# A change to a kernel

A Trainium2 kernel in raw Bass. Each change is traced through the code before it is run; then its result is given, and at the end why.

## The inputs

The reference program's inputs, by name, type and shape:

~~~text
L0_attn_x: float32 [1, 2048, 128]
L0_attn_Wq: float32 [128, 128]
L0_attn_bq: float32 [128]
L0_attn_Wk: float32 [128, 128]
L0_attn_bk: float32 [128]
L0_attn_Wv: float32 [128, 128]
L0_attn_bv: float32 [128]
L0_attn_q_conv: float32 [128, 4]
L0_attn_k_conv: float32 [128, 4]
L0_attn_v_conv: float32 [128, 4]
L0_attn_Wa: float32 [128, 16]
L0_attn_ba: float32 [16]
L0_attn_Wb: float32 [128, 16]
L0_attn_bb: float32 [16]
L0_attn_Wg: float32 [128, 128]
L0_attn_bg: float32 [128]
L0_attn_gn_scale: float32 [128]
L0_attn_gn_bias: float32 [128]
L0_attn_Wo: float32 [128, 128]
L0_attn_bo: float32 [128]
L0_ffn_Wr1: float32 [128, 64]
L0_ffn_br1: float32 [64]
L0_ffn_ln_scale: float32 [64]
L0_ffn_ln_bias: float32 [64]
L0_ffn_Wr2: float32 [64, 8]
L0_ffn_br2: float32 [8]
L0_ffn_W1: float32 [8, 128, 1024]
L0_ffn_b1: float32 [8, 1024]
L0_ffn_W2: float32 [8, 512, 128]
L0_ffn_b2: float32 [8, 128]
L1_attn_ln1_scale: float32 [128]
L1_attn_ln1_bias: float32 [128]
L1_attn_Wq: float32 [128, 16, 8]
L1_attn_bq: float32 [16, 8]
L1_attn_Wk: float32 [128, 16, 8]
L1_attn_bk: float32 [16, 8]
L1_attn_Wv: float32 [128, 16, 8]
L1_attn_bv: float32 [16, 8]
L1_attn_Wo: float32 [16, 8, 128]
L1_attn_bo: float32 [128]
L1_attn_ln2_scale: float32 [128]
L1_attn_ln2_bias: float32 [128]
L1_attn_W1: float32 [128, 512]
L1_attn_b1: float32 [512]
L1_attn_W2: float32 [512, 128]
L1_attn_b2: float32 [128]
L1_ffn_Win: float32 [128, 64]
L1_ffn_bin_: float32 [64]
L1_ffn_W1: float32 [64, 16]
L1_ffn_b1: float32 [64, 16]
L1_ffn_W2: float32 [64, 16]
L1_ffn_b2: float32 [64]
L1_ffn_Wout: float32 [64, 128]
L1_ffn_bout: float32 [128]
L2_attn_wq: float32 [128, 128]
L2_attn_wk: float32 [128, 128]
L2_attn_wv: float32 [128, 128]
L2_attn_wgq: float32 [128, 64]
L2_attn_wgk: float32 [128, 64]
L2_attn_wgv: float32 [128, 64]
L2_attn_r_out_w: float32 [64, 128]
L2_attn_gate_local_w: float32 [16, 8]
L2_attn_gate_remote_w: float32 [16, 8]
L2_attn_w_out: float32 [128, 128]
L2_ffn_W_r: float32 [128, 128]
L2_ffn_W_k: float32 [128, 128]
L2_ffn_W_v: float32 [128, 128]
L2_ffn_mu_r: float32 [128]
L2_ffn_mu_k: float32 [128]
L3_attn_Wq: float32 [128, 1024]
L3_attn_Wkv: float32 [128, 2048]
L3_attn_Wo: float32 [1024, 128]
L3_attn_bo: float32 [128]
L3_ffn_attn_nw: float32 [128]
L3_ffn_attn_nb: float32 [128]
L3_ffn_wg: float32 [128, 8]
L3_ffn_inter_w: float32 [8, 128, 512]
L3_ffn_inter_b: float32 [8, 512]
L3_ffn_output_w: float32 [8, 512, 128]
L3_ffn_output_b: float32 [8, 128]
L3_ffn_res_inter_w: float32 [128, 512]
L3_ffn_res_inter_b: float32 [512]
L3_ffn_res_output_w: float32 [512, 128]
L3_ffn_res_output_b: float32 [128]
L3_ffn_res_coef: float32 [128, 2]
~~~

## The kernel

This version passes the check below. Parts that the changes do not touch are left out, as marked.

~~~python
import math
from contextlib import ExitStack, contextmanager
import concourse.bass as bass
from concourse import mybir
F32 = mybir.dt.float32
ALU = mybir.AluOpType
ACT = mybir.ActivationFunctionType
AX = mybir.AxisListType
ds = bass.ds
P = 128
TOK = 2048
CH = 512
NCH = TOK // CH
NT = TOK // P
# ... lines 15 to 44 left out
    at, n = {}, 0
# ... lines 46 to 48 left out
        at[name] = n
        n += rows
    return at, -(-n // P)
def constants(nc, m, inp, alloc, x_dram):
    at, tiles = row_of_vectors()
    m.at = at
    m.ident = alloc("ident", [P, P])
# ... lines 56 to 63 left out
    m.col = lambda name, i=0, n=P: m.cols[0:n, at[name] + i:at[name] + i + 1]
    with ExitStack() as own:
        rows = own.enter_context(sbuf(nc, "vector_rows", [P, tiles, P]))
        turned = own.enter_context(psum(nc, "vectors_turned", [P, tiles, CH]))
        with stage(nc, "rows_zeroed", "ones_set", "shaped", "rows_loaded", "vectors_turned", "cols_ready",
# ... lines 69 to 71 left out
            def _(pool):
# ... lines 73 to 79 left out
                pool.affine_select(out=m.pick[:].rearrange("p e (h d) -> p e h d", d=HD),
                                   in_=m.pick[:].rearrange("p e (h d) -> p e h d", d=HD),
                                   compare_op=ALU.is_equal, fill=0.0, base=0,
# ... lines 83 to 92 left out
                pool.affine_select(out=m.hdiv[:], in_=m.hdiv[:], compare_op=ALU.is_ge, fill=0.0, base=31,
                                   pattern=[[32, 4]], channel_multiplier=-1).then_inc(shaped, 1)
            def load(eng, names):
                for name in names:
                    tile, r = divmod(at[name], P)
# ... lines 98 to 114 left out
            def _(dve):
# ... lines 116 to 122 left out
                dve.tensor_reduce(m.eye8[:], m.ident[:].rearrange("p (h e) -> p e h", e=HD),
                                  AX.X, ALU.max).then_inc(cols_ready, 1)
            @block.tensor
            def _(pe):
                pe.wait_ge(shaped, 6)
                pe.wait_ge(rows_loaded, 16 * len(VECTORS))
                for t in range(tiles):
                    pe.transpose(turned[:, t, 0:P], rows[:, t, :], m.ident[:]).then_inc(vectors_turned, 1)
def turn_in(nc, m):
    with ExitStack() as own:
        ps = own.enter_context(psum(nc, "x_turned", [P, NCH, CH]))
        with stage(nc, "x_turned", "xT_ready") as (block, x_turned, xT_ready):
            @block.tensor
            def _(pe):
                for n in range(NT):
                    c, k = divmod(n, CH // P)
                    pe.transpose(ps[:, c, k * P:(k + 1) * P], m.xn[:, n * P:(n + 1) * P], m.ident[:]).then_inc(x_turned, 1)
# ... lines 140 to 144 left out
def turn_out(nc, m, out_dram):
    with ExitStack() as own:
        xtm = own.enter_context(sbuf(nc, "y_token_major", [P, NT, P]))
        ps = own.enter_context(psum(nc, "y_turned", [P, NCH, CH]))
        with stage(nc, "y_turned", "y_copied", "y_stored") as (block, y_turned, y_copied, y_stored):
            @block.tensor
            def _(pe):
                for n in range(NT):
                    c, k = divmod(n, CH // P)
                    pe.transpose(ps[:, c, k * P:(k + 1) * P], m.x[:, n * P:(n + 1) * P], m.ident[:]).then_inc(y_turned, 1)
# ... lines 155 to 237 left out
    sb = lambda name, shape: own.enter_context(sbuf(nc, name, shape))
# ... lines 239 to 248 left out
def l0_project(nc, m, r, w):
    with ExitStack() as own:
        sb = lambda name, shape: own.enter_context(sbuf(nc, name, shape))
# ... lines 252 to 255 left out
        ps = own.enter_context(psum(nc, "proj", [P, 2, 4, CH]))
# ... lines 257 to 260 left out
        with stage(nc, "padded", "projected", "biased", "tap", "silued", "squared", "summed", "rooted", "logged",
# ... lines 262 to 299 left out
            def _(act):
                def add_bias(i):
                    for c in range(NCH):
                        act.wait_ge(projected, i * NCH + c + 1)
                        act.activation(raw[:, i % 2, 3 + c * CH:3 + (c + 1) * CH], ps[:, i % 2, c, :], ACT.Identity,
                                       bias=m.col(QKV[i][1])).then_inc(biased, 1)
# ... lines 306 to 329 left out
        with stage(nc, "widened", "bias_turned", "bias_ready", "a_logits", "b_logits", "g_logits", "a_ready", "b_ready", "g_ready", "used") as (
# ... lines 331 to 346 left out
            def _(act):
# ... lines 348 to 353 left out
                for c in range(NCH):
                    act.wait_ge(g_logits, c + 1)
                    act.activation(r.gate[:, cs(c)], ps[:, 0, c, :], ACT.Silu, bias=m.col("L0_attn_bg")).then_inc(g_ready, 1)
# ... lines 357 to 374 left out
        sb = lambda name, shape: own.enter_context(sbuf(nc, name, shape))
# ... lines 376 to 446 left out
def l0_output(nc, m, inp, r):
    with ExitStack() as own:
        sb = lambda name, shape: own.enter_context(sbuf(nc, name, shape))
# ... lines 450 to 453 left out
        ps = own.enter_context(psum(nc, "group_sums", [P, CH]))
        po = own.enter_context(psum(nc, "out_proj", [P, NCH, CH]))
        with stage(nc, "summed", "over_heads", "std_ready", "chain", "gated", "projected", "added") as (
# ... lines 457 to 470 left out
            def _(dve):
# ... lines 472 to 485 left out
                link(dve.tensor_tensor(st[:, 6:7], st[:, 4:5], m.col("L0_attn_gn_scale"), ALU.mult))
                link(dve.tensor_scalar(r.o[:], r.o[:], st[:, 5:6], st[:, 6:7], ALU.add, ALU.mult))
                for c in range(NCH):
                    dve.scalar_tensor_tensor(out=r.o[:, cs(c)], in0=r.o[:, cs(c)], scalar=m.col("L0_attn_gn_bias"),
                                             in1=r.gate[:, cs(c)], op0=ALU.add, op1=ALU.mult).then_inc(gated, 1)
                for c in range(NCH):
                    dve.wait_ge(projected, c + 1)
                    dve.scalar_tensor_tensor(out=m.x[:, cs(c)], in0=po[:, c, :], scalar=m.col("L0_attn_bo"),
# ... lines 494 to 497 left out
def expert_weights(nc, m, h, width, w, bias, k, renormalize, wT, kept=None, post=None):
    SH = [P, NT, EXPERTS]
    SQ = [P, NT, EXPERTS, EXPERTS]
    with ExitStack() as own:
        sb = lambda name, shape: own.enter_context(sbuf(nc, name, shape))
# ... lines 503 to 509 left out
        with stage(nc, "lower_set", "lower_shaped", "logits_ready", "less_max", "exp_ready", "chain", "w_ready", "w_turned", "m_turned",
# ... lines 511 to 514 left out
            def _(pool):
                pool.memset(lower[:], 1.0).then_inc(lower_set, 1)
                pool.wait_ge(lower_set, 1)
                pool.affine_select(out=lower[:], in_=lower[:], compare_op=ALU.is_gt, fill=0.0, base=0,
                                   pattern=[[1, EXPERTS], [-1, EXPERTS]], channel_multiplier=0).then_inc(lower_shaped, 1)
            @block.tensor
            def _(pe):
# ... lines 522 to 527 left out
                for n in range(NT):
                    c, k4 = divmod(n, CH // P)
                    mm = pe.transpose(turned[0:EXPERTS, c, k4 * P:(k4 + 1) * P], p[:, n, :], m.ident[:])
                mm.then_inc(w_turned, 1)
                if kept is not None:
                    pe.wait_ge(w_copied, 1)
                    for n in range(NT):
                        c, k4 = divmod(n, CH // P)
                        mm = pe.transpose(turned[0:EXPERTS, c, k4 * P:(k4 + 1) * P], sel[:, 0, n, :], m.ident[:])
# ... lines 537 to 579 left out
def expert_sum(nc, m, src, w1, w2, halves, b1, b2, wT, scan=None):
    HT = halves * FT
    with ExitStack() as own:
        sb = lambda name, shape: own.enter_context(sbuf(nc, name, shape))
# ... lines 584 to 594 left out
        with stage(nc, "w_loaded0", "w_loaded1", "bias_ready", "up_ready", "activated", "hid_ready",
# ... lines 596 to 623 left out
            def _(pool):
                if scan:
                    pool.wait_ge(z_set, 2)
                def one(e, par, last):
# ... lines 628 to 639 left out
            def _(pe):
# ... lines 641 to 651 left out
                def one(e, par, last):
                    pe.wait_ge(loaded[par], (e - par) * 16 + 32)
                    for c in range(NCH):
# ... lines 655 to 665 left out
                        ahead = scan and not (last and c >= 2)
# ... lines 667 to 678 left out
            def _(act):
                def copy_kq(batch, half, part):
                    act.wait_ge(kq_spread, batch * 4 + part + 1)
                    k = part % 2 * 4
                    act.activation(scan.kq[:, half, part // 2, k:k + 4, :, :].rearrange("p e t j -> p (e t j)"), scan.ps[:],
# ... lines 684 to 687 left out
                def one(e, par, last):
                    act.wait_ge(bias_ready, e + 1)
                    for c in range(NCH):
# ... lines 691 to 705 left out
                        if scan and not (last and c >= 2):
# ... lines 707 to 711 left out
            def _(dve):
                def row(i, e, c):
                    dve.wait_ge(spread, i - 1 if c >= 2 else e * NCH)
                    dve.tensor_scalar(wrow[:, c % 2, :], wT[:, cs(c)], m.ident[0:EXPERTS, ds(e, 1)], None, ALU.mult)\
# ... lines 716 to 737 left out
                if not scan:
                    def plain(e, par, last):
# ... lines 740 to 757 left out
                def one(e, par, last):
# ... lines 759 to 792 left out
def layer0_router(nc, m, inp, wT, loads):
    with ExitStack() as own:
        sb = lambda name, shape: own.enter_context(sbuf(nc, name, shape))
# ... lines 796 to 800 left out
        with psum(nc, "router_up", [R, NCH, CH]) as ps, stage(nc, "up", "biased") as (block, up, biased):
# ... lines 802 to 806 left out
            def _(act):
                for c in range(NCH):
                    act.wait_ge(up, c + 1)
                    act.activation(h[:, cs(c)], ps[:, c, :], ACT.Identity, bias=m.col("L0_ffn_br1", 0, R)).then_inc(biased, 1)
        layernorm(nc, m, h, h, 1e-6, width=R, scale=m.col("L0_ffn_ln_scale", 0, R), bias=m.col("L0_ffn_ln_bias", 0, R),
# ... lines 812 to 815 left out
        sb = lambda name, shape: own.enter_context(sbuf(nc, name, shape))
# ... lines 817 to 839 left out
def layer3_experts(nc, m, inp):
    CAP = max(4, TOK // EXPERTS)
    with ExitStack() as own:
        sb = lambda name, shape: own.enter_context(sbuf(nc, name, shape))
# ... lines 844 to 849 left out
        layernorm(nc, m, m.xn, y, 1e-12, scale=m.col("L3_ffn_attn_nw"), bias=m.col("L3_ffn_attn_nb"),
# ... lines 851 to 853 left out
        with psum(nc, "coef_logits", [P, 2, CH]) as cps, psum(nc, "res_up", [P, 4, CH]) as ups, \
# ... lines 855 to 858 left out
            def _(dve):
# ... lines 860 to 866 left out
                for c in range(NCH):
                    dve.wait_ge(down, c + 1)
                    dve.scalar_tensor_tensor(out=cf[:, 0, cs(c)], in0=yps[:, c % 2, :], scalar=m.col("L3_ffn_res_output_b"),
# ... lines 870 to 892 left out
            def _(act):
# ... lines 894 to 897 left out
                for c in range(NCH):
                    if c >= 2:
                        act.wait_ge(down, c - 1)
                    for f in range(FT):
                        act.wait_ge(up, c * FT + f + 1)
                        act.activation(hid[:, c % 2, f, :], ups[:, f, :], ACT.Gelu_apprx_tanh,
                                       bias=m.col("L3_ffn_res_inter_b", f)).then_inc(hidden, 1)
        expert_sum(nc, m, y, inp["L3_ffn_inter_w"], inp["L3_ffn_output_w"], 1, "L3_ffn_inter_b", "L3_ffn_output_b", wT)
def hidden_mlp(nc, m, src, wa, wb, b1, b2, base):
    with ExitStack() as own:
        hid = own.enter_context(sbuf(nc, "mlp_hidden", [P, 2, FT, CH]))
        ups, yps = own.enter_context(psum(nc, "mlp_up", [P, 4, CH])), own.enter_context(psum(nc, "mlp_down", [P, 2, CH]))
        with stage(nc, "up", "hidden", "down", "based", "added") as (block, up, hidden, down, based, added):
# ... lines 911 to 924 left out
            def _(act):
                for c in range(NCH):
                    if c >= 2:
                        act.wait_ge(down, c - 1)
                    for f in range(FT):
                        act.wait_ge(up, c * FT + f + 1)
                        act.activation(hid[:, c % 2, f, :], ups[:, f, :], ACT.Gelu_apprx_tanh, bias=m.col(b1, f))\
                           .then_inc(hidden, 1)
            @block.gpsimd
            def _(pool):
                for c in range(NCH):
                    pool.tensor_tensor(m.x[:, cs(c)], m.x[:, cs(c)], base[:, cs(c)], ALU.add).then_inc(based, 1)
            @block.vector
            def _(dve):
                for c in range(NCH):
                    dve.wait_ge(down, c + 1)
                    dve.wait_ge(based, c + 1)
                    dve.scalar_tensor_tensor(out=m.x[:, cs(c)], in0=yps[:, c % 2, :], scalar=m.col(b2),
                                             in1=m.x[:, cs(c)], op0=ALU.add, op1=ALU.add).then_inc(added, 1)
def layer1_attention(nc, m, inp):
    KEPS = 1e-3
    with ExitStack() as own:
        sb = lambda name, shape: own.enter_context(sbuf(nc, name, shape))
# ... lines 948 to 955 left out
        layernorm(nc, m, m.xn, y, 1e-6, scale=m.col("L1_attn_ln1_scale"), bias=m.col("L1_attn_ln1_bias"), loads=loads)
# ... lines 957 to 960 left out
        with ExitStack() as inner:
# ... lines 962 to 964 left out
            with stage(nc, "kv_tokens", "q_logits", "kv_raw", "k_ready", "v_ready", "kv_sum", "ones_set", "blocks", "q_ready",
# ... lines 966 to 990 left out
                def _(act):
                    for c in range(NCH):
                        act.wait_ge(q_logits, c + 1)
                        act.activation(q[:, cs(c)], qps[:, c, :], ACT.Relu, bias=m.col("L1_attn_bq")).then_inc(q_biased, 1)
# ... lines 995 to 1016 left out
        with ExitStack() as inner:
# ... lines 1018 to 1020 left out
            with stage(nc, "num_ready", "den_ready", "logged", "inverted", "attn_ready", "projected", "res_ready", "res_biased") as (
# ... lines 1022 to 1047 left out
                def _(dve):
                    def residual(c):
                        dve.wait_ge(projected, c + 1)
                        dve.scalar_tensor_tensor(out=xres[:, cs(c)], in0=ops[:, c % 2, :], scalar=m.col("L1_attn_bo"),
# ... lines 1052 to 1060 left out
        layernorm(nc, m, xres, y, 1e-6, scale=m.col("L1_attn_ln2_scale"), bias=m.col("L1_attn_ln2_bias"),
                  loads=[(wa[:], inp["L1_attn_W1"]), (wb[:], inp["L1_attn_W2"].rearrange("(t p) n -> p t n", p=P))])
        hidden_mlp(nc, m, y, wa, wb, "L1_attn_b1", "L1_attn_b2", xres)
def layer1_ffn(nc, m, inp):
# ... lines 1065 to 1067 left out
    with ExitStack() as own:
        sb = lambda name, shape: own.enter_context(sbuf(nc, name, shape))
# ... lines 1070 to 1078 left out
        with stage(nc, "ones_set", "shaped", "scaled", "units_in", "units_ready", "spread", "hidden", "summed", "biased",
# ... lines 1080 to 1082 left out
            def _(pool):
# ... lines 1084 to 1087 left out
                pool.affine_select(out=v, in_=v, compare_op=ALU.is_equal, fill=0.0, base=0,
                                   pattern=[[-PER, UT], [-1, PER], [0, INNER]], channel_multiplier=1).then_inc(shaped, 1)
                pool.affine_select(out=unit_cols[:], in_=unit_cols[:], compare_op=ALU.is_ge, fill=0.0, base=0,
                                   pattern=[[P, UT], [-INNER, U]], channel_multiplier=1).then_inc(shaped, 1)
                pool.wait_ge(shaped, 2)
                pool.affine_select(out=unit_cols[:], in_=unit_cols[:], compare_op=ALU.is_ge, fill=0.0, base=INNER - 1,
                                   pattern=[[-P, UT], [INNER, U]], channel_multiplier=-1).then_inc(shaped, 1)
            @block.tensor
            def _(pe):
# ... lines 1097 to 1102 left out
                def add_up(k):
                    c, i = divmod(k, UT)
# ... lines 1105 to 1109 left out
                for k in range(NCH * UT):
                    c, i = divmod(k, UT)
# ... lines 1112 to 1124 left out
            def _(act):
                for k in range(NCH * UT):
                    c, i = divmod(k, UT)
# ... lines 1128 to 1130 left out
                    act.activation(hid[:, k % 2, :], hps[:, k % 2, :], ACT.Relu, bias=m.col("L1_ffn_b1", i),
                                   scale=m.col("L1_ffn_W1", i)).then_inc(hidden, 1)
            @block.vector
            def _(dve):
                dve.wait_ge(shaped, 3)
                for i in range(UT):
                    dve.tensor_scalar(unit_cols[:, i, :], unit_cols[:, i, :], m.col("L1_ffn_W2", i), None, ALU.mult)\
                       .then_inc(scaled, 1)
                for c in range(NCH):
                    dve.wait_ge(units_in, c + 1)
                    dve.tensor_scalar(s[:, cs(c)], sps[:, c % 2, :], m.col("L1_ffn_bin_", 0, U), None, ALU.add)\
                       .then_inc(units_ready, 1)
                for c in range(NCH):
                    dve.wait_ge(summed, (c + 1) * UT)
                    dve.tensor_scalar(g[:, cs(c)], gps[:, c % 2, :], m.col("L1_ffn_b2", 0, U), None, ALU.add).then_inc(biased, 1)
                for c in range(NCH):
                    dve.wait_ge(out_ready, c + 1)
                    dve.scalar_tensor_tensor(out=m.x[:, cs(c)], in0=ops[:, c % 2, :], scalar=m.col("L1_ffn_bout"),
                                             in1=m.x[:, cs(c)], op0=ALU.add, op1=ALU.add).then_inc(added, 1)
def layer2_ffn(nc, m, inp):
    with ExitStack() as own:
        sb = lambda name, shape: own.enter_context(sbuf(nc, name, shape))
# ... lines 1153 to 1159 left out
        ps = own.enter_context(psum(nc, "rk", [P, 4, CH]))
        vps = own.enter_context(psum(nc, "v", [P, 2, CH]))
        mus = ("L2_ffn_mu_r", "L2_ffn_mu_k")
        with stage(nc, "w_turned", "w_ready", "om_ready", "zeroed", "prev_ready", "first", "mixed", "r_logits", "k_logits",
# ... lines 1164 to 1167 left out
            def _(pe):
                for i in range(3):
                    pe.transpose(wps[:, i * P:(i + 1) * P], w[:, i, :], m.ident[:]).then_inc(w_turned, 1)
# ... lines 1171 to 1200 left out
            def _(dve):
                dve.wait_ge(w_turned, 3)
                dve.tensor_copy(wt[:].rearrange("p i n -> p (i n)"), wps[:, 0:3 * P]).then_inc(w_ready, 1)
                for i in range(2):
                    dve.tensor_scalar(om[:, i:i + 1], m.col(mus[i]), -1.0, 1.0, ALU.mult, ALU.add).then_inc(om_ready, 1)
# ... lines 1206 to 1208 left out
                for c in range(NCH):
                    for i in range(2):
                        dve.tensor_scalar(mix[:, i, cs(c)], prev[:, cs(c)], om[:, i:i + 1], None, ALU.mult).then_inc(first, 1)
                        dve.wait_ge(first, 2 * c + i + 1)
                        dve.scalar_tensor_tensor(out=mix[:, i, cs(c)], in0=m.xn[:, cs(c)], scalar=m.col(mus[i]),
# ... lines 1214 to 1221 left out
def l2_window(nc, m, inp, r):
    STEPS = TOK // (2 * WIN)
    KW = 2 * WIN
    with ExitStack() as own:
        sb = lambda name, shape: own.enter_context(sbuf(nc, name, shape))
        xpad = sb("x_padded", [P, WIN + TOK])
        kg = sb("k_groups", [P, 4, WIN + TOK])
        mask = sb("window_mask", [P, KW])
# ... lines 1230 to 1244 left out
        with stage(nc, "padded", "k_cut", "masks_set", "vmask_set", "q_masked", "x_copied", "v_raw", "scored",
                      "v_masked", "shifted", "maxed", "less_max", "exped", "totaled", "inverted", "p_ready",
                      "turned", "pt_ready", "out_raw", "out_picked", "local_ready") as (
                block, padded, k_cut, masks_set, vmask_set, q_masked, x_copied, v_raw, scored, v_masked, shifted,
                maxed, less_max, exped, totaled, inverted, p_ready, turned, pt_ready, out_raw, out_picked,
# ... lines 1250 to 1260 left out
            def at(t, s, off):
                return t[:, s * KW + off:s * KW + off + KW] if isinstance(s, int) else t[:, ds(s * KW + off, KW)]
            G8 = [P, 8, KW]
            @block.gpsimd
            def _(pool):
# ... lines 1266 to 1268 left out
                pool.memset(mask[:], 0.0).then_inc(masks_set, 1)
                pool.wait_ge(masks_set, 1)
                for q in range(4):
                    part = mask[q * WIN:(q + 1) * WIN, :]
                    pool.affine_select(out=part, in_=part, compare_op=ALU.is_gt, fill=NEG, base=0,
                                       pattern=[[1, KW]], channel_multiplier=-1).then_inc(masks_set, 1)
                pool.wait_ge(masks_set, 5)
                for q in range(4):
                    part = mask[q * WIN:(q + 1) * WIN, :]
                    pool.affine_select(out=part, in_=part, compare_op=ALU.is_ge, fill=NEG, base=WIN,
                                       pattern=[[-1, KW]], channel_multiplier=1).then_inc(masks_set, 1)
                pool.wait_ge(masks_set, 9)
                for b in range(2):
                    pool.tensor_copy(mask0[:, b, :], mask[:]).then_inc(masks_set, 1)
# ... lines 1283 to 1307 left out
            def _(pe):
# ... lines 1309 to 1326 left out
                def back(s, k):
# ... lines 1328 to 1332 left out
                    for i in range(4):
                        mm = pe.transpose(tps[:, par, i * P:(i + 1) * P],
                                          x[:, k, 2 * i:2 * i + 2, :].rearrange("p g j -> p (g j)"), m.ident[:])
# ... lines 1336 to 1351 left out
            def _(act):
                def exp(s, k):
                    act.wait_ge(less_max, s + 1)
                    act.activation(x[:, k], x[:, k], ACT.Exp).then_inc(exped, 1)
# ... lines 1356 to 1366 left out
            def _(dve):
# ... lines 1368 to 1378 left out
                def front(s, k):
# ... lines 1380 to 1395 left out
                    else:
                        dve.scalar_tensor_tensor(out=x[:, k], in0=sps[:, par, :].rearrange("p (g j) -> p g j", j=KW),
                                                 scalar=HD ** -0.5, in1=mask[:].unsqueeze(1).to_broadcast(G8),
# ... lines 1399 to 1401 left out
                def middle(s, k):
                    dve.wait_ge(exped, s + 1)
# ... lines 1404 to 1427 left out
def l2_latent(nc, m, inp, r):
# ... lines 1429 to 1431 left out
    with ExitStack() as own:
        sb = lambda name, shape: own.enter_context(sbuf(nc, name, shape))
# ... lines 1434 to 1449 left out
        with stage(nc, "mask_set", "pooled", "kv_raw", "blocks", "q_raw", "q_ready", "scored", "shifted", "maxed",
                      "less_max", "exped", "totaled", "inverted", "p_ready", "turned", "pt_ready", "out_raw",
                      "rem_ready") as (
                block, mask_set, pooled, kv_raw, blocks, q_raw, q_ready, scored, shifted, maxed, less_max, exped,
# ... lines 1454 to 1470 left out
            def _(pool):
                pool.memset(lmask[:], 0.0).then_inc(mask_set, 1)
                pool.wait_ge(mask_set, 1)
                for q in range(4):
                    part = lmask[q * 32:(q + 1) * 32]
                    pool.affine_select(out=part, in_=part, compare_op=ALU.is_ge, fill=NEG, base=q,
# ... lines 1477 to 1483 left out
            def _(pe):
# ... lines 1485 to 1499 left out
                def body(n, k):
# ... lines 1501 to 1509 left out
                    for i in range(4):
                        mm = pe.transpose(tps[:, par, i * P:(i + 1) * P],
                                          x[:, k, 2 * i:2 * i + 2, :].rearrange("p g j -> p (g j)"), m.ident[:])
# ... lines 1513 to 1523 left out
            def _(act):
# ... lines 1525 to 1529 left out
                def exp(n, k):
                    act.wait_ge(less_max, n + 1)
                    act.activation(x[:, k], x[:, k], ACT.Exp).then_inc(exped, 1)
# ... lines 1533 to 1548 left out
            def _(dve):
# ... lines 1550 to 1562 left out
                for i in range(4):
                    for half in range(2):
                        h = 2 * i + half
                        rows = slice(half * 64, half * 64 + 64)
# ... lines 1567 to 1580 left out
                def middle(n, k):
                    dve.wait_ge(exped, n + 1)
# ... lines 1583 to 1601 left out
def layer2_attention(nc, m, inp):
    with ExitStack() as own:
        sb = lambda name, shape: own.enter_context(sbuf(nc, name, shape))
# ... lines 1605 to 1611 left out
        with ExitStack() as inner:
            r.k = inner.enter_context(sbuf(nc, "l2_k", [P, TOK]))
            with psum(nc, "qk_proj", [P, 2, NCH, CH]) as ps, stage(nc, "q_raw", "k_raw", "q_ready", "k_ready", "gates") as (
# ... lines 1615 to 1626 left out
                def _(dve):
                    for i, name in enumerate(("L2_attn_gate_local_w", "L2_attn_gate_remote_w")):
                        dve.tensor_scalar(gate_w[:, i, :], m.head_ones[:], m.col(name), None, ALU.mult).then_inc(gates, 1)
# ... lines 1630 to 1682 left out
F16 = mybir.dt.float16
def weave(a, b, early=0.0):
    out, i = [], 0
    for j, y in enumerate(b):
        while i < len(a) and i * len(b) <= (j + early) * len(a):
            out.append(a[i])
            i += 1
        out.append(y)
    return out + a[i:]
def layer3_attention(nc, m, inp):
# ... lines 1693 to 1698 stand in the diff
    ORDER = [NT - 1 - p // 2 if p % 2 == 0 else p // 2 for p in range(NT)]
    BLOCKS = NT + 1
    hi = slice(DH, P)
    UNITS = [("q", c) for c in range(NCH)] + [("k", c) for c in range(NCH)] + [("v", i) for i in range(2)]
    UNIT_AT = {(0, 0): 0, (1, 0): 1, (1, 1): 2, (2, 0): 3, (3, 0): 4, (3, 1): 5, (4, 0): 6, (5, 0): 7, (5, 1): 8, (6, 0): 9}
    UBANK, OBANK = 6, 7
    RING = 3
    slots, slot_of = [None], {}
    for p in range(2, NT + 2):
        for half in (1, 0):
            slot_of[p, half] = len(slots)
            slots.append((p, half))
    assert len(slots) % RING == 0
    for p in range(2):
        for half in (1, 0):
            slot_of[p, half] = slot_of[NT + p, half] - len(slots)
    def banks(p, half):
        s = slot_of[p, half] % RING
        return slice(2 * s, 2 * s + 2)
    exps_of = lambda p: (1, 0) if ORDER[p] >= NT // 2 else (0,)
    exps_before = lambda p: sum(len(exps_of(x)) for x in range(p))
    NEXP = exps_before(NT)
    exps_by = lambda p, half: exps_before(p) + exps_of(p).index(half) + 1
    def place(p):
        t = ORDER[p]
        return p // 2 % 2, (0 if p % 2 == 0 else ORDER[p - 1] + 1), t + 1
    held_by = lambda p: (p - 4, p - 3) if p in (0, 2) else (p - 4,)
    def wait(eng, sem, value):
        if not isinstance(value, int) or value > 0:
            eng.wait_ge(sem, value)
    def heads(eng, prologue, head, epilogue):
        prologue(lambda per_head, k, ahead=0: per_head * (ahead - 1) + k)
        def pair(i, first, last):
            for par in range(2):
                head(lambda per_head, k, ahead=0: i * (2 * per_head) + (par + ahead) * per_head + k,
                     par, i * 2 + par, first and par == 0, last and par == 1)
# ... lines 1735 to 1744 left out
    def shift(at, par, p, n=NT):
        d = p // n
        return (lambda per_head, k, ahead=0: at(per_head, k, ahead + d)), (par if d == 0 else 1 - par), p % n
    with ExitStack() as own:
        sb = lambda name, shape, dt=F32: own.enter_context(nc.sbuf_tensor(f"{name}_{nc.next_id()}", shape, dt))
        o_all = sb("o_all", [P, NT, H * DH])
        with ExitStack() as inner:
            sb = lambda name, shape, dt=F32: inner.enter_context(nc.sbuf_tensor(f"{name}_{nc.next_id()}", shape, dt))
            wq, wk, wv = sb("w_q2", [P, 2, DH]), sb("w_k2", [P, 2, DH]), sb("w_v", [P, DH])
            qs2, kh2, kl2 = (sb(n, [P, 2, TOK], F16) for n in ("q_pair", "k_high", "k_low"))
            v2 = sb("v_pair", [P, 2, NT, VW], F16)
# ... lines 1756 to 1762 stand in the diff
            ps = inner.enter_context(psum(nc, "scores", [P, 8, CH]))
            flat = lambda x: x.rearrange("p b c -> p (b c)")
            o_pair = ps[:, OBANK, :].rearrange("p (r c) -> p r c", r=2)
            with stage(nc, "w_loaded", "const_set", "q_raw", "k_raw", "v_raw", "q_high", "q_low", "k_highs",
                       "k_lows", "v_high", "v_low", "scored", "half_maxed", "biased", "exped", "masked",
                       "p_high", "p_low", "hT0", "hT1", "hT2", "hT3", "lT0", "lT1", "lT2", "lT3",
                       "summed", "o_out", "den_set", "den_inverted", "o_summed", "o_ready") as (
                    block, w_loaded, const_set, q_raw, k_raw, v_raw, q_high, q_low, k_highs, k_lows, v_high, v_low,
                    scored, half_maxed, biased, exped, masked, p_high, p_low,
# ... lines 1772 to 1775 left out
                def turned_before(eng, turned, at, p):
                    for before in held_by(p):
                        now, _, b = shift(at, 0, before)
                        wait(eng, turned[b % 4], now(16 * PER_SLOT, turns_by(b)))
                @block.sync
                def _(sp):
# ... lines 1782 to 1786 left out
                    def turn_high(at, p):
                        buf, b0, n = place(p)
                        wait(sp, p_high, at(NT, p + 1))
                        wait(sp, summed, at(PAIRS, p // 2 + 1 - 2))
                        sp.dma_start_transpose(pTh[:, buf, b0:b0 + n, :], flat(ph[:, buf, b0:b0 + n, :]))\
                          .then_inc(high_turned[p % 4], 16)
                    def turn_low(at, p):
                        buf, b0, n = place(p)
                        wait(sp, p_low, at(NT, p + 1))
                        sp.dma_start_transpose(pTl[:, buf, b0:b0 + n, :], flat(pl[:, buf, b0:b0 + n, :]))\
# ... lines 1797 to 1801 left out
                    def head(at, par, h, first, last):
                        for p in range(NT):
                            if not first or p >= 1:
                                turn_low(*shift(at, par, p - 1)[::2])
# ... lines 1806 to 1809 left out
                    def epilogue(at):
                        turn_low(*shift(at, 0, -1)[::2])
                    heads_in_line(prologue, head, epilogue)
                @block.gpsimd
                def _(pool):
                    def finish(at, par, h, piece):
                        n = slice(piece * NT // 2, (piece + 1) * NT // 2)
                        if piece == 0:
                            wait(pool, o_out, at(PAIRS, PAIRS))
                        part = lambda a: raw[:, par, n, a:a + DH]
                        pool.tensor_tensor(part(0), part(0), part(DH), ALU.add).then_inc(o_summed, 1)
                        wait(pool, o_summed, at(2, piece + 1))
                        wait(pool, den_inverted, at(1, 1))
# ... lines 1823 to 1833 stand in the diff
                        turned_before(pool, low_turned, at, p)
# ... lines 1835 to 1849 stand in the diff
                                before, before_par, _ = shift(at, par, -1)
                                finish(before, before_par, h - 1, (p - 8) // 2)
                    def epilogue(at):
                        low(*shift(at, 0, -1)[::2])
                        for piece in range(2):
                            finish(shift(at, 0, -1)[0], 1, H - 1, piece)
                    heads(pool, prologue, head, epilogue)
                @block.tensor
                def _(pe):
                    def free(at, p, half, first):
                        slot, ahead = slot_of[p, half] - RING, 0
# ... lines 1861 to 1866 left out
                        p, half = slots[slot]
                        if first and ahead and p < NT:
                            return
                        now, _, p = shift(at, 0, p)
                        wait(pe, half_maxed, now(2 * NT, 2 * p + 2 - half, ahead))
                        if half in exps_of(p):
                            wait(pe, exped, now(NEXP, exps_by(p, half), ahead))
                    def unit_free(at, u):
# ... lines 1875 to 1879 left out
                        wait(pe, done, at(each, k + 1, ahead))
                    def project(at, u, b):
                        kind, c = UNITS[u]
                        if u == 0:
                            wait(pe, w_loaded, at(80, 80, 1))
# ... lines 1885 to 1892 left out
                                      start=True, stop=True).then_inc(done, 1)
                    def scores(at, par, p, half):
                        b = banks(p, half)
                        now, par, p = shift(at, par, p)
                        if p == 0 and half == 1:
                            wait(pe, q_low, now(NCH, NCH))
                            wait(pe, k_lows, now(NCH, NCH))
                        q = qs2[:, par, ORDER[p] * P:(ORDER[p] + 1) * P]
                        for k, start in ((kh2, True), (kl2, False)):
# ... lines 1902 to 1907 stand in the diff
                        work = products(pair)
                        mine = work[piece * len(work) // pieces:(piece + 1) * len(work) // pieces]
                        for p, part, b in mine:
                            buf, b0, n = place(p)
                            if b == 0:
                                wait(pe, (high_turned, low_turned)[part][p % 4], at(16 * PER_SLOT, turns_by(p)))
                            if (p, part, b) == work[0]:
                                wait(pe, o_out, at(PAIRS, pair))
                                if pair == 0:
                                    wait(pe, v_low, at(2, 2))
                            mm = pe.matmul(o_pair[:, p % 2, 0:VW], (pTh, pTl)[part][:, buf, b0 + b, :], v2[:, par, b, :],
                                           start=(part == 0 and b == 0), stop=(part == 1 and b == n - 1))
                        if piece == pieces - 1:
                            mm.then_inc(summed, 1)
                    def head(at, par, h, first, last):
                        for s in range(PAIRS):
                            for i in range(2):
                                for half in (1, 0):
                                    if not (last and s == PAIRS - 1):
                                        free(at, 2 * s + 2 + i, half, first)
                                        scores(at, par, 2 * s + 2 + i, half)
# ... lines 1929 to 1934 stand in the diff
                    def prologue(at):
                        for u in range(len(UNITS)):
                            if u >= 2:
                                pe.wait_ge(q_low, min(u - 1, NCH))
                                if u - 1 > NCH:
                                    pe.wait_ge(k_lows, u - 1 - NCH)
                            project(at, u, UBANK + u % 2)
# ... lines 1942 to 1947 stand in the diff
                        for pair in range(-LAG, 0):
                            now, v_par, k = shift(at, 0, pair, PAIRS)
                            add_up(now, v_par, k, 0, 1)
                    heads(pe, prologue, head, epilogue)
                @block.scalar
                def _(act):
                    def high(at, par, u, b):
                        kind, c = UNITS[u]
                        if kind == "q":
                            wait(act, q_raw, at(NCH, c + 1, 1))
                            act.activation(qs2[:, par, cs(c)], ps[:, b, :], ACT.Copy, scale=SCALE).then_inc(q_high, 1)
                        elif kind == "k":
                            wait(act, k_raw, at(NCH, c + 1, 1))
                            act.activation(kh2[:, par, cs(c)], ps[:, b, :], ACT.Copy).then_inc(k_highs, 1)
                        else:
                            wait(act, v_raw, at(2, c + 1, 1))
                            act.activation(v2[:, par, 8 * c:8 * c + 8, 0:DH],
                                           ps[:, b, :].rearrange("p (n d) -> p n d", d=DH), ACT.Copy).then_inc(v_high, 1)
# ... lines 1966 to 1971 stand in the diff
                            act.activation(flat(p32[:, buf, b0 + first:b0 + first + w, :]),
                                           flat(ps[:, banks(p, half), :])[:, 0:w * P], ACT.Exp,
# ... lines 1974 to 1980 stand in the diff
                    def out(at, par, pair):
                        wait(act, summed, at(PAIRS, pair + 1))
                        if pair == 0:
                            wait(act, o_ready, at(2, -2))
                        act.activation(raw[:, par, 2 * pair:2 * pair + 2, :], o_pair[:, :, 0:VW], ACT.Copy).then_inc(o_out, 1)
                    def head(at, par, h, first, last):
                        for s in range(PAIRS):
                            exp(at, 2 * s)
                            if not first or s > LAG:
                                out(*shift(at, par, s - LAG - 1, PAIRS))
                            for i in range(2):
                                if i:
                                    exp(at, 2 * s + 1)
                                if not first or s + i:
                                    split(*shift(at, par, 2 * s + i - 1)[::2])
                                if (s, i) in UNIT_AT and not last:
# ... lines 1997 to 2000 left out
                    def epilogue(at):
                        split(*shift(at, 0, -1)[::2])
                        for pair in range(-LAG - 1, 0):
                            out(*shift(at, 0, pair, PAIRS))
                    heads(act, prologue, head, epilogue)
                @block.vector
                def _(dve):
                    def low(at, par, u, b):
                        kind, c = UNITS[u]
                        if kind == "q":
                            wait(dve, q_high, at(NCH, c + 1, 1))
# ... lines 2012 to 2014 left out
                        elif kind == "k":
                            wait(dve, k_highs, at(NCH, c + 1, 1))
                            dve.tensor_tensor(kl2[:, par, cs(c)], ps[:, b, :], kh2[:, par, cs(c)], ALU.subtract)\
                               .then_inc(k_lows, 1)
                        else:
                            wait(dve, v_high, at(2, c + 1, 1))
# ... lines 2021 to 2023 left out
                    def maxima(at, p):
                        b = [banks(p, half) for half in range(2)]
                        now, _, p = shift(at, 0, p)
                        for half in (1, 0):
                            wait(dve, scored, now(2 * NT, 2 * p + 2 - half))
                            dve.tensor_reduce(mx[:, p % 2, half:half + 1], flat(ps[:, b[half], :]), AX.X, ALU.max, negate=True)\
                               .then_inc(half_maxed, 1)
                        wait(dve, half_maxed, now(2 * NT, 2 * p + 2))
                        wait(dve, exped, now(NEXP, exps_before(p + 1), -1))
                        dve.tensor_scalar(bias[:, p:p + 1], mx[:, p % 2, 0:1], mx[:, p % 2, 1:2], math.log(LIFT),
                                          ALU.min, ALU.add).then_inc(biased, 1)
                    def denominators(at, par):
                        wait(dve, o_out, at(PAIRS, PAIRS))
                        dve.tensor_scalar(den[:, par, 0, :], raw[:, par, :, 2 * DH], EPS * LIFT, None, ALU.add)\
                           .then_inc(den_set, 1)
                        wait(dve, den_set, at(1, 1))
                        dve.reciprocal(den[:, par, 1, :], den[:, par, 0, :]).then_inc(den_inverted, 1)
                    def head(at, par, h, first, last):
                        for s in range(PAIRS):
                            for i in range(2):
                                if not (last and s == PAIRS - 1):
                                    maxima(at, 2 * s + 2 + i)
                                if (s, i) in UNIT_AT and not last:
                                    low(at, 1 - par, UNIT_AT[s, i], UBANK)
                            if s == 3 and not first:
                                denominators(*shift(at, par, -1)[:2])
# ... lines 2050 to 2054 left out
                    def epilogue(at):
                        denominators(shift(at, 0, -1)[0], 1)
# ... lines 2057 to 2063 left out
        with stage(nc, "turned", "copied", "projected", "added") as (block, turned, copied, projected, added):
            @block.tensor
            def _(pe):
                def project(i):
                    c, k = divmod(i, KT)
                    pe.wait_ge(copied, i + 1)
                    pe.matmul(ops[:, c, :], wo[:, k, :], oT[:, i % 2, :], start=(k == 0), stop=(k == KT - 1)).then_inc(projected, 1)
                for i in range(NCH * KT):
                    c, k = divmod(i, KT)
                    if i >= 2:
                        pe.wait_ge(copied, i - 1)
                    for n in range(4):
                        mm = pe.transpose(tps[:, i % 2, n * P:(n + 1) * P], o_all[:, ORDER.index(4 * c + n), k * P:(k + 1) * P], m.ident[:])
# ... lines 2077 to 2088 left out
            def _(dve):
                for c in range(NCH):
                    dve.wait_ge(projected, (c + 1) * KT)
                    dve.scalar_tensor_tensor(out=m.x[:, cs(c)], in0=ops[:, c, :], scalar=m.col("L3_attn_bo"),
# ... lines 2093 to 2124 left out
~~~

## The check

Each version is built for the chip and then run in the instruction-level simulator with its race detector on. The run must end, and the outputs must be finite and agree with the reference within bounds. A version can fail by a data race, a semaphore race, a deadlock, NaN or inf, wrong values, a read of memory that it has not written, or a refusal by the build. The simulator fills memory that was never written with NaN and refuses most reads of bytes that still belong to an earlier tile.

## Change 1, to the kernel above

~~~diff
--- before.py
+++ after.py
@@ -1693,6 +1693,7 @@
     H, DH = 16, 64
     SCALE, EPS = DH ** -0.5, 1e-8
     LIFT = 2.0 ** 14
+    FUTURE = -60000.0
     VW = 2 * DH + 1
     PAIRS = NT // 2
     LAG = 2
@@ -1756,7 +1757,7 @@
             p32 = sb("p", [P, 2, BLOCKS, P])
             ph, pl = sb("p_high", [P, 2, BLOCKS, P], F16), sb("p_low", [P, 2, BLOCKS, P], F16)
             pTh, pTl = sb("pT_high", [P, 2, BLOCKS, P], F16), sb("pT_low", [P, 2, BLOCKS, P], F16)
-            tri = sb("past", [P, P])
+            tri, ident16 = sb("future", [P, P], F16), sb("ident_half", [P, P], F16)
             mx, bias = sb("half_max", [P, 2, 2]), sb("exp_bias", [P, NT])
             raw = sb("o_raw", [P, 2, NT, VW])
             den = sb("den", [P, 2, 2, NT])
@@ -1823,11 +1824,6 @@
                         pool.tensor_tensor(o_all[:, n, ds(h * DH, DH)], part(0),
                                            den[:, par, 1, n].unsqueeze(2).to_broadcast([P, NT // 2, DH]), ALU.mult)\
                             .then_inc(o_ready, 1)
-                    def mask(at, p):
-                        buf, b0, n = place(p)
-                        wait(pool, exped, at(NEXP, exps_before(p + 1)))
-                        diag = p32[:, buf, b0 + n - 1, :]
-                        pool.tensor_tensor(diag, diag, tri[:], ALU.mult).then_inc(masked, 1)
                     def low(at, p):
                         buf, b0, n = place(p)
                         wait(pool, p_high, at(NT, p + 1))
@@ -1835,15 +1831,14 @@
                         pool.tensor_tensor(flat(pl[:, buf, b0:b0 + n, :]), flat(p32[:, buf, b0:b0 + n, :]),
                                            flat(ph[:, buf, b0:b0 + n, :]), ALU.subtract).then_inc(p_low, 1)
                     def prologue(at):
-                        pool.memset(tri[:], 1.0).then_inc(const_set, 1)
+                        pool.memset(tri[:], 0.0).then_inc(const_set, 1)
                         pool.memset(v2[:, :, :, 2 * DH:VW], 1.0).then_inc(const_set, 1)
-                        pool.wait_ge(const_set, 2)
-                        pool.affine_select(out=tri[:], in_=tri[:], compare_op=ALU.is_ge, fill=0.0, base=0,
+                        pool.tensor_copy(ident16[:], m.ident[:]).then_inc(const_set, 1)
+                        pool.wait_ge(const_set, 3)
+                        pool.affine_select(out=tri[:], in_=tri[:], compare_op=ALU.is_ge, fill=FUTURE, base=0,
                                            pattern=[[-1, P]], channel_multiplier=1).then_inc(const_set, 1)
-                        pool.wait_ge(const_set, 3)
                     def head(at, par, h, first, last):
                         for p in range(NT):
-                            mask(at, p)
                             if not first or p >= 1:
                                 low(*shift(at, par, p - 1)[::2])
                             if not first and p in (8, 10):
@@ -1902,6 +1897,12 @@
                             for i in range(2):
                                 mm = pe.matmul(ps[:, b.start + i, :], q, k[:, par, cs(2 * half + i)], start=start, stop=not start)
                         mm.then_inc(scored, 1)
+                    def mask(at, p):
+                        half, col = divmod(ORDER[p % NT], NT // 2)
+                        diag = flat(ps[:, banks(p, half), :])[:, col * P:(col + 1) * P]
+                        now, _, p = shift(at, 0, p)
+                        wait(pe, half_maxed, now(2 * NT, 2 * p + 2 - half))
+                        pe.matmul(diag, ident16[:], tri[:], start=False, stop=True, skip_group_check=True).then_inc(masked, 1)
                     def products(pair):
                         return [(p, part, b) for p in (2 * pair, 2 * pair + 1) for part in range(2) for b in range(ORDER[p] + 1)]
                     def add_up(at, par, pair, piece, pieces):
@@ -1929,6 +1930,10 @@
                                     if half == 1 and (s, i) in UNIT_AT and not last:
                                         unit_free(at, UNIT_AT[s, i])
                                         project(at, UNIT_AT[s, i], UBANK)
+                                    if (i, half) == (0, 0):
+                                        mask(at, 2 * s + 1)
+                                    if (i, half) == (1, 1) and not (last and s == PAIRS - 1):
+                                        mask(at, 2 * s + 2)
                                     if (i, half) != (0, 1) and (not first or s >= LAG):
                                         now, v_par, pair = shift(at, par, s - LAG, PAIRS)
                                         add_up(now, v_par, pair, 2 * i + 1 - half - 1, 3)
@@ -1942,6 +1947,8 @@
                         for p in range(2):
                             for half in (1, 0):
                                 if (p, half) == (1, 0):
+                                    pe.wait_ge(const_set, 4)
+                                    mask(at, NT)
                                     free(shift(at, 0, NT)[0], p, half, False)
                                 scores(at, 1, NT + p, half)
                     def epilogue(at):
@@ -1966,6 +1973,7 @@
                     def exp(at, p):
                         buf, b0, n = place(p)
                         wait(act, biased, at(NT, p + 1))
+                        wait(act, masked, at(NT, p + 1))
                         wait(act, p_low, at(NT, held_by(p)[-1] + 1))
                         for half in exps_of(p):
                             first, w = 8 * half, min(n - 8 * half, 8)
@@ -1974,7 +1982,7 @@
                                            bias=bias[:, p:p + 1]).then_inc(exped, 1)
                     def split(at, p):
                         buf, b0, n = place(p)
-                        wait(act, masked, at(NT, p + 1))
+                        wait(act, exped, at(NEXP, exps_before(p + 1)))
                         turned_before(act, high_turned, at, p)
                         act.activation(flat(ph[:, buf, b0:b0 + n, :]), flat(p32[:, buf, b0:b0 + n, :]), ACT.Copy)\
                            .then_inc(p_high, 1)
~~~

### Trace

1. Hunks in order.
- Adds `FUTURE = -60000.0`.
- `tri` becomes an F16 tile and `ident16` (F16, [P, P]) is added. 512 bytes per partition before, 256 + 256 after.
- Pool loses `mask(at, p)`, which waited on `exped`, multiplied the diagonal of `p32` and incremented `masked`.
- The Pool prologue fills `tri` with 0.0 and then FUTURE, copies `m.ident` into `ident16`, and brings `const_set` to 4. Its last own wait on `const_set` goes.
- PE gains `mask(at, p)`: a matmul into a score bank with `start=False`, after a wait on `half_maxed`, incrementing `masked`.
- PE `head` calls `mask(at, 2*s+1)` at (i, half) = (0, 0) and `mask(at, 2*s+2)` at (1, 1).
- PE prologue waits `const_set` >= 4 and calls `mask(at, NT)` before `free` for (1, 0).
- ACT `exp` gains `wait(act, masked, at(NT, p + 1))`.
- ACT `split` waits on `exped` instead of `masked`.

2. Values. `affine_select` keeps 0 where partition - column >= 0 and writes FUTURE elsewhere. -60000 lies inside the fp16 range of 65504. The product `ident16.T @ tri` equals `tri`. In `scores`, `q` is the stationary operand, so the output partition is the query and the column is the key. The future is column > partition, which matches. Exp of roughly -60000 is 0, as the old multiply gave. The values agree.

3. Accumulation bits. Does `start=False` add or overwrite? Each score bank gets a `start=True` matmul with `kh2` over 512 columns, then one with `kl2` and `start=False`. The Trainium skill's PSUM page states that a matmul without `first_mm` adds where the bit is set, and that engine reads leave the bits alone. The 128 columns of the diagonal have their bits set, provided the bank still holds that block. That proviso is tested below.

4. Operand legality. Both matmul operands are F16 in SBUF and the output is fp32 in PSUM. The Pool copy and select touch SBUF only. `ident16` and `tri` are written before `const_set` reaches 4, and PE waits for 4 before its first mask. Net SBUF growth is zero.

5. Which half holds the diagonal? `ORDER` is 15, 0, 14, 1, 13, 2, ... Even p has ORDER >= 8, hence half 1; odd p has ORDER 0 to 7, hence half 0. For p = 1: `divmod(0, 8)` = (0, 0), so the block is (1, 0), columns 0 to 127.

6. Ring slots. `slots` starts with `None` at index 0. Then (2,1)=1, (2,0)=2, (3,1)=3, (3,0)=4, (4,1)=5, (4,0)=6, (5,1)=7, ..., (16,1)=29, (16,0)=30, (17,1)=31, (17,0)=32. The length is 33, and 33 % 3 = 0 satisfies the assert. So (0,1)=-4, (0,0)=-3, (1,1)=-2, (1,0)=-1. Bank pairs by slot % 3: (0,1) 2, (0,0) 0, (1,1) 1, (1,0) 2, (2,1) 1, (2,0) 2, (3,1) 0, (3,0) 1. The empty slot 0 shortens the distance from (1,0) to the next user of its banks: that user is (2,0).

7. PE prologue: scores (0,1), scores (0,0), scores (1,1), then `mask(at, NT)`. Here p = 16 shifts to p = 0 and half = 1, with a wait for `half_maxed` >= 1. DVE `maxima` increments after reading (0,1), so this can be met; the DVE prologue lines are left out, but it needs only scores already issued. `masked` becomes 1. ACT may then run exp(0), and `exped` becomes 2. Next `free` for (1,0) looks at slot -1 - 3 = -4, which is (0,1), and its exp is no longer blocked. Scores (1,0) go into banks 4 and 5.

8. First head, s = 0, i = 0, half = 1: `free(2,1)` looks at slot 1 - 3 = -2, which is (1,1). `exps_of(1)` is `(0,)`, so only `half_maxed` is awaited. Scores (2,1) are issued.

9. First head, s = 0, i = 0, half = 0. The loop body first executes `free(at, 2, 0, first)` and `scores(at, par, 2, 0)`; only after these comes `if (i, half) == (0, 0): mask(at, 2 * s + 1)`. What does this `free` wait for? Slot 2 - 3 = -1, which names entry 32, (17, 0). Lines 1861 to 1866 are left out. Still, the list index -1 or 32 gives the same entry, and only that block was the last user of banks 4 and 5. The early return needs p < NT, and 17 is not. `shift` turns 17 into p = 1 of the current head. Half 0 is in `exps_of(1)`, so `wait(pe, exped, ...)` uses `exps_by(1, 0)` = 2 + 0 + 1 = 3.

10. Who brings `exped` to 3? ACT's exp(1). It now starts with `wait(act, masked, at(NT, p + 1))`, which is `masked` >= 2. Who brings `masked` to 2? The only increments left are in PE's `mask`; the Pool one is deleted. The prologue call gave 1, and the second is `mask(at, 1)`, behind the blocked `free(2,0)` in PE's own program. PE waits on ACT and ACT waits on PE. The cycle has no other way out.

11. Could the hidden lines skip that wait? The diagonal of (1,0) would then be added after scores (2,0) had overwritten banks 4 and 5, and exp(1) would read the wrong block. The printed wait on `exped` is exactly what guards that reuse, so the hang is what the code shows.

12. Middle trip: s = 1, mask(3) concerns (3,0), slot 4, next reused by slot 7 = (5,1). Mask(3) comes after scores (4,0), slot 6, and therefore in time. Mask(2) concerns (2,1), slot 1, reused by slot 4 = (3,0); it is issued after (3,1), also in time. Last trip of a head, s = 7: mask(15) concerns (15,0), slot 28, reused by slot 31 = (17,1), issued later. Only p = 1, beside the empty slot, is late.

13. Removed waits. `split` formerly waited for the Pool's multiply; now `exped` through exp(p) covers the `p32` writes. Pool `low` waits `p_high`, which follows `split`, hence also exp. The dropped wait on `const_set` in Pool is taken over by PE's wait for 4. These close.

14. Weighing: the values, bits, dtypes and space hold. The cycle in steps 9 and 10 is independent of timing and is met in the first head at the second position's mask. The forecast is a deadlock between PE at `free(2,0)` and ACT at exp(1).

Verdict before the run: it deadlocks (chance of passing: 4 in 100).

### Result

The version deadlocked.

~~~text
DeadlockException: Deadlock detected!
simulate(): machine quiescent with 33 timeline(s) still parked — deadlock:
  core 0 I-10160: parked on SemWait { wait: SyncWait { sync_type: semaphore, id: 114, ant_name: Some("exped_8208"), wait_mode: sem_ge_imm, wait_value: Some(3), wait_reg: None }, receive_overhead_ns: 29 }
  core 0 I-13830: parked on SemWait { wait: SyncWait { sync_type: semaphore, id: 115, ant_name: Some("masked_8209"), wait_mode: sem_ge_imm, wait_value: Some(2), wait_reg: None }, receive_overhead_ns: 8 }
  core 0 I-15000: parked on SemWait { wait: SyncWait { sync_type: semaphore, id: 111, ant_name: Some("scored_8205"), wait_mode: sem_ge_imm, wait_value: Some(6), wait_reg: None }, receive_overhead_ns: 7 }
[cut]
~~~

## Trying a fix

Steps 9 and 10 found it: `exped` wait 3 is PE's `free` for (2,0), `masked` wait 2 is ACT's exp(1), and `scored` wait 6 is DVE awaiting scores (2,0). The odd mask has to precede that `free`; waiving the wait would lose the block.

~~~diff
--- before.py
+++ after.py
@@ -1925,4 +1925,6 @@
                             for i in range(2):
                                 for half in (1, 0):
+                                    if (i, half) == (0, 0):
+                                        mask(at, 2 * s + 1)
                                     if not (last and s == PAIRS - 1):
                                         free(at, 2 * s + 2 + i, half, first)
@@ -1931,6 +1933,4 @@
                                         unit_free(at, UNIT_AT[s, i])
                                         project(at, UNIT_AT[s, i], UBANK)
-                                    if (i, half) == (0, 0):
-                                        mask(at, 2 * s + 1)
                                     if (i, half) == (1, 1) and not (last and s == PAIRS - 1):
                                         mask(at, 2 * s + 2)
~~~

`mask(at, 1)` needs `half_maxed` 4, which needs only the four score blocks of the prologue, so `masked` reaches 2 and exp(1) frees banks 4 and 5. Mask order and count stay: one in the prologue, sixteen per head, fifteen in the last. Odd masks come earlier, each waiting for maxima over blocks issued in the trip before. The remaining risk is a race or a wrong value that the hang hid, perhaps through left-out lines; it looks small. Chance of passing: 88 in 100.

The patched version passed the check.

The run confirms that the patched version ends in the simulator with outputs accepted; it was not run on a chip. The patch cures the fault. It moves every odd mask although only p = 1 was late, so for s >= 1 scores (2s+2, 0) now also wait for the maxima of (2s+1, 0), which the ring does not need. "issued in the trip before" fails for the first `mask(at, 1)`: the prologue issued its blocks.

## Why change 1 failed

The rule comes from the code: on one engine, a wait must not precede the increment that it depends on. Before the change `masked` rose in the Pool's program, after `exped`, and exp(1) did not wait for it, so PE's `free` held nothing back that exp(1) needed. A chip would likely hang too, because the cycle lies in the program's semaphore waits; not run.

The trace in hindsight. The forecast was right. Steps 9 and 10 decided it. Step 7 rested on the left-out DVE prologue and step 9 on the left-out lines of `free`; the parked `exped` >= 3 settles that the wait is issued. Steps 2 to 4, on values, written bits and operands, are supported by the patched version, which keeps those lines, in the simulator only.

To carry over. When work that gates a consumer moves onto the engine that also waits for that consumer to free a buffer, check for each ring slot, the irregular one at the wrap first, that the work is issued before the wait for that slot's reuse.
